# A change to a kernel

A Trainium2 kernel in raw Bass. Each change is traced through the code before it is run; then its result is given, and at the end why.

## The inputs

From the reference program:

~~~python
kernel_name = 'mk_adaln_d1_jaxref_r8_98bcf5'
~~~

The reference program's inputs, by name, type and shape:

~~~text
L0_attn_x: float32 [2, 1024, 128]
L0_attn_c_attn_w: float32 [384, 128]
L0_attn_c_attn_b: float32 [384]
L0_attn_q2l_w: float32 [32, 8]
L0_attn_q2l_b: float32 [32]
L0_attn_kv2l_w: float32 [32, 8]
L0_attn_kv2l_b: float32 [32]
L0_attn_l2o_w: float32 [8, 32]
L0_attn_l2o_b: float32 [8]
L0_attn_wqk_w: float32 [32, 32]
L0_attn_wqk_b: float32 [32]
L0_attn_cproj_w: float32 [128, 128]
L0_attn_cproj_b: float32 [128]
L0_ffn_w_router: float32 [128]
L0_ffn_W1: float32 [128, 512]
L0_ffn_b1: float32 [512]
L0_ffn_W2: float32 [512, 128]
L0_ffn_b2: float32 [128]
L0_c: float32 [2, 128]
L0_wmod: float32 [128, 768]
~~~

## The kernel

This version passes the check below. Parts that the changes do not touch are left out, as marked.

~~~python
from contextlib import ExitStack
import numpy as np
import concourse.bass as bass
from concourse import mybir
F32 = mybir.dt.float32
F32R = mybir.dt.float32r
BF16 = mybir.dt.bfloat16
ACT = mybir.ActivationFunctionType
ALU = mybir.AluOpType
AX = mybir.AxisListType
B, T, C = 2, 1024, 128
H, HD, L = 16, 8, 32
F = 512
KEEP = T // 2
G = 4
NG = H // G
NU = B * NG
NT = T // 128
QD = B * T // 512
FT = F // 128
COMPARES = 3 * NT - 2
SR = 3 * L
NEG = -3.0e38
MASKED = -1.0e30
EPS = 1e-5
HALVES = [1, 0]
CHUNKS = [(ph, q, k, max(0, 128 * k - 512 * q), 512 - max(0, 128 * k - 512 * q))
          for ph, q in enumerate(HALVES) for k in range(4 * (q + 1))]
NC = len(CHUNKS)
DIAG = [n for n, (_, q, k, _, _) in enumerate(CHUNKS) if 128 * k >= 512 * q]
LAST = [max(n for n in range(NC) if CHUNKS[n][0] == ph) for ph in range(2)]
def max_width(i, part):
    return min(512, 128 * (i + 1) - 512 * part)
MAXES = [(ph, i, part, j, max(1, min(G, 512 // max_width(i, part))))
         for ph, q in enumerate(HALVES) for part in range(q, -1, -1) for i in range(4 * q, 4 * q + 4)
         for j in range(0, G, max(1, min(G, 512 // max_width(i, part))))]
NM = len(MAXES)
RING = 3
LAG = 2
FIRST_MAX = 1
ORDER = [0, 1, 3, 2]
LATE = {(NU - 2, 6): [("yT", 0)], (NU - 2, 7): [("x1", 0), ("yT", 1)], (NU - 2, 8): [("x1", 1), ("z", 0)],
# ... lines 43 to 46 left out
TAIL = [("yT", 2), ("norm", 1), ("x1", 2), ("rank", 0), ("yT", 3), ("z", 2), ("x1", 3), ("z", 3),
# ... lines 48 to 50 left out
LATE_BANK = {"yT": (4,) * 4, "x1": (5,) * 4, "zT": (7,) * 4, "router": (4,) * 4,
             "compare": (7,) * 2, "rank": (5,) * 2, "f2": (5, 7, 6, 7)}
F1_BANK = ((4, 5, 7, 4), (5, 7, 4, 5), (0, 1, 2, 3), (0, 1, 2, 3))
MAPS_AT = 2
ROWS_AT = 5
PROJ = [(a, half, rot) for a in range(2) for half in HALVES for rot in range(2)]
JOBS = {(0, 0): ("proj", 0), (0, 1): ("proj", 1), (1, 0): ("proj", 2), (1, 1): ("proj", 3),
# ... lines 58 to 60 left out
ROPE_STEP = {1: (0, 1), 2: (0, 0), 3: (1, 1), 5: (1, 0)}
KH_STEP = {5: 1, 7: 0}
KL_STEP = {6: 1, 8: 0}
STEP_COST, COPY_COST, HIGH_COST, JOB_COST, LATE_COST, BEFORE_COST, MAX_COST = 400, 600, 600, 650, 800, 2000, 90
def plan(t):
    prep, first = t + 2 < NU, FIRST_MAX if t >= 0 else 0
    act = [(G * w + STEP_COST + COPY_COST * (c in COPY_STEP) if t >= 0 else BEFORE_COST) +
           HIGH_COST * (c in KH_STEP and prep) +
           JOB_COST * sum(JOBS.get((c, p), ("norm", 0))[0] != "norm" and prep for p in range(2)) +
           LATE_COST * len(LATE.get((t, c), ())) for c, (_, _, _, _, w) in enumerate(CHUNKS)]
    cost = [max_width(i, part) * n + MAX_COST for _, i, part, _, n in MAXES]
    steps, m, at, phases = [], 0, 0, 0
    for c in range(NC):
        mine = []
        while m < NM and c >= first and at + cost[m] / 2 < sum(cost) * sum(act[first:c + 1]) / sum(act[first:]):
# ... lines 76 to 79 left out
        for left, rest in ((4, [("scores", 0)]), (3, [JOBS.get((c, 0)), ("scores", 1)]),
# ... lines 81 to 83 left out
            mine = mine[share:]
        if phases < 2 and (c == NC - 1 or m > NM_END[phases]):
            order.append(("turn", phases))
            phases += 1
        steps.append(order)
    return steps
COPY_STEP = [(LAST[ph] + LAG + 1) % NC for ph in range(2)]
NM_END = [max(m for m in range(NM) if MAXES[m][0] == ph) + 1 for ph in range(2)]
STEPS = {t: plan(t) for t in range(-1, NU)}
BANKED = {t: [x for order in STEPS[t] for x in order if x[0] not in ("scores", "values")] for t in STEPS}
def adaln_block(nc, d, out):
    with ExitStack() as ctx:
        def sb(name, shape, dt=F32):
            return ctx.enter_context(nc.sbuf_tensor(name, shape, dt))
        def sem(name):
            return ctx.enter_context(nc.semaphore(name))
# ... lines 100 to 113 left out
        ones = sb("ones", [128, 128])
        wsplit = sb("wsplit", [SR, 4, 128], F32R)
        bqk = sb("bqk", [128, 1])
        w2g = sb("w2g", [128, B, FT, C])
# ... lines 118 to 123 left out
        vu = [sb(f"vu{p}", [128, NT, G, 32]) for p in range(2)]
        parts = sb("parts", [128, 4, T], F32R)
        rope = sb("rope", [128, 2, T])
        s8 = sb("s8", [SR, 2, T], F32R)
        probs = sb("probs", [128, RING, G, 512])
        oc = sb("oc", [128, 2, 512])
# ... lines 130 to 146 left out
        with ExitStack() as shared:
            stack = [shared.enter_context(nc.sbuf_tensor(f"stack{p}", [128, 2, 2, G, 512], F32R))
# ... lines 149 to 155 left out
        diag = extra[:, 1282:2818].rearrange("p (r b c) -> p r b c", r=6, b=B)
        wraw = extra[0:SR, 2818:3330].rearrange("p (k m) -> p k m", k=4)
        m8 = extra[:, 3330:3458]
        l2oT, kvrep, kvb = extra[0:L, 3458:3586], extra[0:L, 3586:3714], extra[0:L, 3714:3715]
        whi = parts[0:SR, 0, 0:512].rearrange("p (k m) -> p k m", k=4)
        q8 = stack[1][:].rearrange("p a h j n -> p (a h j n)").rearrange("p (k n) -> p k n", k=4)
        z2 = extra[:, 0:2048].rearrange("p (t c) -> p t c", c=C)
        res = extra[:, 2048:4096].rearrange("p (t c) -> p t c", c=C)
# ... lines 164 to 166 left out
        proc = late[:, 6144:8192].rearrange("p (t c) -> p t c", c=C)
        actT = parts[:].bitcast(F32).rearrange("p k n -> p (k n)").rearrange("p (s f n) -> p s f n", s=2, f=FT)
        fin = late2[:, 4096:6144].rearrange("p (t c) -> p t c", c=C)
        before = [rope[:, n // 2, :].bitcast(BF16)[:, T * (n % 2):T * (n % 2) + T] for n in range(4)] + \
                 [tables[:].bitcast(BF16)[:, T * n:T * n + T] for n in range(4)]
        ps = ctx.enter_context(nc.psum_tensor("ps", [128, 8, 512], F32))
        E = [ps[:, 0:2, :], ps[:, 2:4, :]]
        O = ps[:, 6, :]
        def work(t, kind, n):
            banks = (4, 5, 7) if t >= 0 else (4, 5, 7, 3)
            return banks[BANKED[t].index((kind, n)) % len(banks)]
        FIRST = [("proj", 0), ("proj", 1), ("proj", 4), ("proj", 5), ("wqk", 0), ("proj", 2), ("proj", 3), ("wqk", 1),
                 ("proj", 6), ("proj", 7)]
        first_proj = [n for kind, n in FIRST if kind == "proj"]
        def prep_bank(u, kind, n):
            return (5, 6, 7, 0, 1, 2, 3, 4, 5, 6)[FIRST.index((kind, n))] if u == 0 else work(u - 2, kind, n)
        def proj_count(u, n):
            return 8 * u + (first_proj.index(n) if u == 0 else n) + 1
        def rope_count(u, a, half):
            ph = HALVES.index(half)
            return 4 * u + (2 * ph + a if u == 0 else 2 * a + ph) + 1
        def rope_at(u, a, half):
            n = 512 * (1 - a if u == 0 else half)
            return slice(n, n + 512)
        x_in = [sem(f"x_in{i}") for i in range(QD)]
        mod_in, qkv_in, attn_in, ffn_in, const_in = (sem(n) for n in (
            "mod_in", "qkv_in", "attn_in", "ffn_in", "const_in"))
        memsets = sem("memsets")
        silu_e, silu_done, mod_mm = (sem(n) for n in ("silu_e", "silu_done", "mod_mm"))
        gates_done, gao_done, diag_done, bc_mm, bc_done = (sem(n) for n in (
            "gates_done", "gao_done", "diag_done", "bc_mm", "bc_done"))
        m8_mm, m8_done, yb_mm, yb_done, wo_mm, wo_done = (sem(n) for n in (
            "m8_mm", "m8_done", "yb_mm", "yb_done", "wo_mm", "wo_done"))
        dve_step = sem("dve_step")
        stats, std_done, zn_done, zn_tr, hT_done = (sem(n) for n in (
            "stats", "std_done", "zn_done", "zn_tr", "hT_done"))
        qk_mm, qkH_done, qkL_done, v_mm, v_done = (sem(n) for n in (
            "qk_mm", "qkH_done", "qkL_done", "v_mm", "v_done"))
        wsplit_done, xadd_done, w2g_done = (sem(n) for n in ("wsplit_done", "xadd_done", "w2g_done"))
        q8_out, s8_in = [sem(f"q8_out{b}") for b in range(B)], sem("s8_in")
        proj_mm, proj_ev, rope_done, rope_step = (sem(n) for n in ("proj_mm", "proj_ev", "rope_done", "rope_step"))
        wqk_mm, qH_done, qL_done, kH_done, kL_done = (sem(n) for n in (
            "wqk_mm", "qH_done", "qL_done", "kH_done", "kL_done"))
        keys_in, queries_in = ([sem(f"{name}{h}") for h in range(2)] for name in ("keys_in", "queries_in"))
        row_in, vu_done = [sem(f"row_in{h}") for h in range(2)], sem("vu_done")
        tails, tails_in = sem("tails"), sem("tails_in")
        max_mm, max_done, nm_step, nm_done, nm_tr, nmT_done = (sem(n) for n in (
            "max_mm", "max_done", "nm_step", "nm_done", "nm_tr", "nmT_done"))
        score_mm, exp_done, sel_done, pv_mm, o_done = (sem(n) for n in (
            "score_mm", "exp_done", "sel_done", "pv_mm", "o_done"))
        o_tr, ynat_done, yT_mm, yT_done, x1_mm, x1_done = (sem(n) for n in (
            "o_tr", "ynat_done", "yT_mm", "yT_done", "x1_mm", "x1_done"))
        stats2, std2, z2_done, zT_mm, h2T_done, sc_mm, srow_done = (sem(n) for n in (
            "stats2", "std2", "z2_done", "zT_mm", "h2T_done", "sc_mm", "srow_done"))
        f1_mm, gelu_done, f2_mm, proc_done, res_step, res_done = (sem(n) for n in (
            "f1_mm", "gelu_done", "f2_mm", "proc_done", "res_step", "res_done"))
        scol_mm = sem("scol_mm")
        scol_done, gt_done, rank_mm, sig_done, wsel_done, fin_done, out_done = (sem(n) for n in (
            "scol_done", "gt_done", "rank_mm", "sig_done", "wsel_done", "fin_done", "out_done"))
        scratch = nc.dram_tensor("q8_scratch", [128, 4, B * T], F32, kind="Internal").ap()
        block = ctx.enter_context(nc.Block())
        CA, SA, CB, SBC, GA, GAO, GB, GBC, GBS, GB2 = range(10)
        ROWS = [GA, GAO, GB, GBC, GBS, GB2]
        BQ, BK, QB, QRB, KB, KRB, WB, LOB, CPB, B2 = range(10)
        B1 = 10
        @block.sync
        def _(sp):
            xd = d["x"].rearrange("b (t p) c -> p (b t) c", p=128)
            for i in range(QD):
                sp.dma_start(xs[:, 4 * i:4 * i + 4, :], xd[:, 4 * i:4 * i + 4, :]).then_inc(x_in[i], 16)
                if i == 0:
                    sp.dma_start(consts[:], d["consts"]).then_inc(const_in, 16)
            sp.dma_start(tables[:], d["tables"]).then_inc(attn_in, 16)
            for b in range(B):
                sp.dma_start(w2g[:, b], d["w2"]).then_inc(ffn_in, 16)
            def load_s8(u):
                b, g = (u // NG, u % NG)
                for s, part in enumerate((0, 1, 0)):
                    src = scratch[g * 32:(g + 1) * 32, part::2, b * T:(b + 1) * T]
                    if u == 0:
                        src = q8[0:32, part::2, 0:T].bitcast(F32)
                    sp.dma_start(s8[s * 32:(s + 1) * 32, :, :].bitcast(F32), src).then_inc(s8_in, 16)
            for b in range(B):
                sp.wait_ge(qkH_done, 4 * (b + 1))
                sp.wait_ge(qkL_done, 4 * (b + 1))
                if b == 0:
                    load_s8(0)
                sp.dma_start(scratch[:, :, b * T:(b + 1) * T],
                             q8[:, :, b * T:(b + 1) * T].bitcast(F32)).then_inc(q8_out[b], 16)
            def load_half(u, half):
                n, ph = slice(512 * half, 512 * half + 512), HALVES.index(half)
                for done in (qH_done, qL_done, kH_done, kL_done):
                    sp.wait_ge(done, 2 * u + ph + 1)
                if u >= 2:
                    sp.wait_ge(score_mm, 2 * (NC * (u - 2) + LAST[ph] + 1))
                for a, rows, landed in ((1, (2, 2, 3), keys_in), (0, (0, 1, 0), queries_in)):
                    for s, part in enumerate(rows):
                        sp.dma_start(stack[u % 2][s * 32:(s + 1) * 32, a, half].bitcast(F32),
                                     parts[:, part, n].bitcast(F32)).then_inc(landed[half], 16)
            for t in range(-2, NU):
                if t == -2:
                    load_half(0, HALVES[0])
                    sp.wait_ge(q8_out[0], 16)
                if t + 3 < NU:
                    sp.wait_ge(proj_mm, 8 * (t + 3))
                    load_s8(t + 3)
                for half in HALVES:
                    if t + 2 < NU and (t > -2 or half != HALVES[0]):
                        load_half(t + 2, half)
                if t == -2:
                    sp.wait_ge(s8_in, 96)
                    sp.wait_ge(q8_out[1], 16)
                    sp.wait_ge(tails, 2)
                    sp.dma_start(stack[1][SR:128].bitcast(F32), stack[0][SR:128].bitcast(F32)).then_inc(tails_in, 16)
            od = out.rearrange("b (t p) c -> p (b t) c", p=128)
            for k, i in enumerate(ORDER):
                sp.wait_ge(fin_done, 4 * (k + 1))
                sp.dma_start(od[:, 4 * i:4 * i + 4, :], fin[:, 4 * i:4 * i + 4, :]).then_inc(out_done, 16)
            sp.wait_ge(out_done, 16 * QD)
        @block.scalar
        def _(act):
            act.dma_start(extra[:, 0:770], d["mod"]).then_inc(mod_in, 16)
            act.dma_start(extra[:, 770:1282], d["qkv"]).then_inc(qkv_in, 16)
            act.dma_start(wraw, d["wlat"]).then_inc(attn_in, 16)
            act.dma_start(weights[:], d["weights"]).then_inc(attn_in, 16)
            act.dma_start(extra[0:L, 3458:3715], d["vmap"]).then_inc(attn_in, 16)
            act.wait_ge(mod_in, 16)
            nc.scalar.activation(sig[:, 0:B], cT, ACT.Exp, scale=-1.0).then_inc(silu_e, 1)
            act.wait_ge(memsets, 1)
            def deviation(i):
                act.wait_ge(stats, 4 * (i + 1))
                nc.scalar.activation(std[:, 4 * i:4 * i + 4], mv[:, 4 * i:4 * i + 4, 1], ACT.Sqrt,
                                     bias=epsc[:, 0:1]).then_inc(std_done, 1)
            deviation(0)
            deviation(1)
            def qk_high(i, a):
                act.wait_ge(qk_mm, 2 * i + a + 1)
                nc.scalar.activation(q8[:, 2 * a, 512 * i:512 * i + 512], ps[:, 2 + a, :], ACT.Identity,
                                     bias=cols[:, BQ + a:BQ + a + 1]).then_inc(qkH_done, 1)
# ... lines 306 to 319 left out
            def projected(t, n):
                a, half, rot = PROJ[n]
                u, ph = t + 2, HALVES.index(half)
                act.wait_ge(proj_mm, proj_count(u, n))
                if u == 0 and n in (2, 3):
                    act.wait_ge(wqk_mm, 1)
                if u == 0 and n in (6, 7):
                    act.wait_ge(kH_done, 1)
                    act.wait_ge(kL_done, 1)
                if a == 0 and u > 0:
                    last_k = 2 if u == 1 else 2 * u - 1 + ph
                    act.wait_ge(kH_done, last_k)
                    act.wait_ge(kL_done, last_k)
                if a == 1 and u > 0:
                    act.wait_ge(wqk_mm, 2 * u + ph + 1)
                bias = cols[:, QB + 2 * a + rot:QB + 2 * a + rot + 1]
                nc.scalar.activation(rope[:, rot, rope_at(u, a, half)], ps[:, prep_bank(u, "proj", n), :], ACT.Identity,
                                     bias=bias).then_inc(proj_ev, 1)
            def q_high(t, ph):
                u, half = t + 2, HALVES[ph]
                act.wait_ge(wqk_mm, 2 * u + ph + 1)
                if u >= 1:
                    act.wait_ge(queries_in[half], 48 * u)
                nc.scalar.activation(parts[:, 0, 512 * half:512 * half + 512], ps[:, prep_bank(u, "wqk", ph), :],
                                     ACT.Identity, bias=bqk[:, 0:1]).then_inc(qH_done, 1)
            def k_high(t, half):
                u = t + 2
                act.wait_ge(rope_done, rope_count(u, 1, half))
                if u >= 1:
                    act.wait_ge(keys_in[half], 48 * u)
                nc.scalar.copy(parts[:, 2, 512 * half:512 * half + 512],
                               rope[:, 0, rope_at(u, 1, half)]).then_inc(kH_done, 1)
            def exps(t, c, pair):
                _, q, k, off, w = CHUNKS[c]
                act.wait_ge(score_mm, 2 * NC * t + 2 * c + pair + 1)
                if NC * t + c >= RING:
                    act.wait_ge(pv_mm, NC * t + c - RING + 1)
                nc.scalar.activation(probs[:, c % RING, 2 * pair:2 * pair + 2, 0:w], E[pair][:, :, 0:w],
                                     ACT.Exp).then_inc(exp_done, 1)
            def turned(v, ph):
                act.wait_ge(nm_tr, 2 * v + ph + 1)
                half = HALVES[ph]
                if v >= 1:
                    act.wait_ge(row_in[half], 16 * v)
                nc.scalar.copy(nmT[half], ps[0:8 * G, work(v - 1, "turn", ph), 0:128]).then_inc(nmT_done, 1)
                act.wait_ge(nmT_done, 2 * v + ph + 1)
                if v == 0:
                    act.wait_ge(tails_in, 16)
                if v >= 2:
                    act.wait_ge(score_mm, 2 * (NC * (v - 2) + LAST[ph] + 1))
                act.dma_start(stack[v % 2][SR:SR + 2, 0, half].bitcast(F32).rearrange("p j n -> p (j n)"),
                              nmT[half]).then_inc(row_in[half], 16)
            def o_copy(t, ph):
                q = HALVES[ph]
                act.wait_ge(pv_mm, NC * t + LAST[ph] + 1)
                if t >= 1:
                    act.wait_ge(o_tr, 2 * (t - 1) + ph + 1)
                nc.scalar.copy(oc[:, q], O).then_inc(o_done, 1)
            def late(kind, k):
# ... lines 379 to 388 left out
                                         bias=epsc[:, 0:1]).then_inc(std2, 1)
                elif kind == "zT":
                    act.wait_ge(zT_mm, k + 1)
                    act.wait_ge(score_mm, 2 * NC * (NU - 1))
                    nc.scalar.activation(h2T[:, n5], ps[:, LATE_BANK["zT"][k], :], ACT.Identity,
                                         bias=gate[:, SBC, b:b + 1], scale=gate[:, CB, b:b + 1]).then_inc(h2T_done, 1)
                elif kind == "router":
                    act.wait_ge(sc_mm, k + 1)
                    nc.scalar.copy(srow[:, n5], ps[:, LATE_BANK["router"][k], :]).then_inc(srow_done, 1)
                elif kind == "weights":
                    act.wait_ge(scol_done, k + 1)
                    nc.scalar.activation(sig[:, NT * k:NT * k + NT], scol[:, NT * k:NT * k + NT], ACT.Exp,
                                         scale=-1.0).then_inc(sig_done, 1)
                elif kind == "gelu":
                    for h in range(2):
                        act.wait_ge(keys_in[h], 48 * NU)
                        act.wait_ge(queries_in[h], 48 * NU)
                    for f in range(FT):
                        act.wait_ge(f1_mm, FT * k + f + 1)
                        if k >= 2:
                            act.wait_ge(f2_mm, k - 1)
                        nc.scalar.activation(actT[:, s, f, :], ps[:, F1_BANK[k][f], :], ACT.Gelu_apprx_tanh,
                                             bias=cols[:, B1 + f:B1 + f + 1]).then_inc(gelu_done, 1)
            def diagonals():
                act.wait_ge(gao_done, 1)
                for n, which in enumerate(ROWS):
                    for b in range(B):
                        ins = nc.scalar.activation(diag[:, n, b, :], ident, ACT.Copy, scale=gate[:, which, b:b + 1])
                ins.then_inc(diag_done, 1)
            def rows_out(n):
                act.wait_ge(bc_mm, n + 1)
                nc.scalar.copy(bc[:].rearrange("p r b c -> p (r b c)")[:, 512 * n:512 * n + 512],
                               ps[:, n, :]).then_inc(bc_done, 1)
            act.wait_ge(attn_in, 64)
            for kind, n in FIRST:
                if kind == "proj":
                    projected(-2, n)
                else:
                    q_high(-2, n)
                if (kind, n) in (("wqk", 0), ("proj", 7)):
                    k_high(-2, 1 if kind == "wqk" else 0)
            for t in range(-1, NU):
                for c in range(NC):
                    if t == -1 and c == MAPS_AT + 2:
                        diagonals()
                    if t == -1 and c - ROWS_AT in range(3):
                        rows_out(c - ROWS_AT)
                    for kind, n in STEPS[t][c]:
                        if kind == "scores" and t >= 0:
                            exps(t, c, n)
                            if n == 0 and c == COPY_STEP[0]:
                                o_copy(t, 0)
                            if n == 0 and c == COPY_STEP[1] and t >= 1:
                                o_copy(t - 1, 1)
                        elif kind == "proj" and t + 2 < NU:
                            projected(t, n)
                        elif kind == "wqk" and t + 2 < NU:
                            q_high(t, n)
                        elif kind == "turn" and 0 <= t + 1 < NU:
                            turned(t + 1, n)
                    if c in KH_STEP and t + 2 < NU:
                        k_high(t, KH_STEP[c])
                    for kind, k in LATE.get((t, c), ()):
                        late(kind, k)
            for kind, k in TAIL:
                if kind == "norm":
# ... lines 455 to 458 left out
        def _(pool):
            nc.gpsimd.memset(stack[0][SR:128].bitcast(F32), 0.0).then_inc(tails, 1)
            pool.wait_ge(tails, 1)
            nc.gpsimd.memset(stack[0][SR:SR + 2, 1].bitcast(F32), 1.0).then_inc(tails, 1)
            pool.wait_ge(tails, 2)
            def rotate(t, a, half):
                u = t + 2
                n, before_this = 512 * half, 4 * (u - 1) + 2 * a + HALVES.index(half)
                for rot, table in ((0, cosT), (1, sinT)):
                    pool.wait_ge(proj_ev, 8 * u + PROJ.index((a, half, rot)) + 1)
                    r = rope[:, rot, n:n + 512]
                    nc.gpsimd.tensor_tensor(r, r, table[:, n:n + 512], ALU.mult).then_inc(rope_step, 1)
                pool.wait_ge(rope_step, 2 * before_this + 2)
                nc.gpsimd.tensor_tensor(rope[:, 0, n:n + 512], rope[:, 0, n:n + 512], rope[:, 1, n:n + 512],
                                        ALU.add).then_inc(rope_done, 1)
            def k_low(t, half):
                u = t + 2
                pool.wait_ge(kH_done, 2 * u + HALVES.index(half) + 1)
                n = slice(512 * half, 512 * half + 512)
                nc.gpsimd.tensor_tensor(parts[:, 3, n], rope[:, 0, n], parts[:, 2, n].bitcast(F32),
                                        ALU.subtract).then_inc(kL_done, 1)
            def residual(k):
                i = ORDER[k]
                b = i // 2
                q = slice(4 * i, 4 * i + 4)
                pool.wait_ge(z2_done, k + 1)
                nc.gpsimd.tensor_tensor(res[:, q, :], z2[:, q, :], bc[:, 3, b:b + 1, :].to_broadcast([128, 4, C]),
                                        ALU.mult).then_inc(res_step, 1)
                pool.wait_ge(res_step, 2 * k + 1)
                nc.gpsimd.tensor_tensor(res[:, q, :], res[:, q, :], xs[:, q, :], ALU.add).then_inc(res_step, 1)
                pool.wait_ge(res_step, 2 * k + 2)
                nc.gpsimd.tensor_tensor(res[:, q, :], res[:, q, :], bc[:, 4, b:b + 1, :].to_broadcast([128, 4, C]),
                                        ALU.add).then_inc(res_done, 1)
            def constants(b):
                pool.wait_ge(bc_done, 3)
                pool.wait_ge(zn_done, QD)
                nc.gpsimd.tensor_tensor(xs[:, NT * b:NT * b + NT, :], xs[:, NT * b:NT * b + NT, :],
                                        bc[:, 1, b:b + 1, :].to_broadcast([128, NT, C]), ALU.add).then_inc(xadd_done, 1)
                pool.wait_ge(ffn_in, 32)
                nc.gpsimd.tensor_tensor(w2g[:, b], w2g[:, b], bc[:, 2, b:b + 1, :].to_broadcast([128, FT, C]),
                                        ALU.mult).then_inc(w2g_done, 1)
            pool.wait_ge(attn_in, 64)
            for t in range(-2, NU):
                for c in range(NC):
                    if t >= 0 and c in DIAG:
                        pool.wait_ge(exp_done, 2 * NC * t + 2 * c + 2)
                        p = probs[:, c % RING, :, 0:128]
                        nc.gpsimd.affine_select(out=p, in_=p, compare_op=ALU.is_ge, fill=0.0, base=0,
                                                pattern=[[0, G], [1, 128]], channel_multiplier=-1).then_inc(sel_done, 1)
                    if 1 <= t <= B and c == NC - 1:
                        constants(t - 1)
                    if -1 <= t and t + 2 < NU:
# ... lines 511 to 520 left out
        def _(dve):
            chain = [0]
            def then(ins):
                chain[0] += 1
                ins.then_inc(dve_step, 1)
                dve.wait_ge(dve_step, chain[0])
# ... lines 527 to 529 left out
            for p in range(2):
                nc.vector.memset(pm[p][:], NEG).then_inc(memsets, 1)
                then(nc.vector.memset(vu[p][:], 0.0))
                nc.vector.memset(vu[p][:, :, :, HD:HD + 1], 1.0).then_inc(memsets, 1)
            def norm_stats(i, done):
                for n in range(4 * i, 4 * i + 4):
                    ins = nc.vector.bn_stats(bst[:, n, :], xs[:, n, :])
                then(ins)
                for n in range(4 * i, 4 * i + 4):
                    nc.vector.bn_aggr(mv[:, n, :], bst[:, n, :]).then_inc(done, 1)
            def normalise(i, dst):
                then(nc.vector.reciprocal(rstd[:, 4 * i:4 * i + 4], std[:, 4 * i:4 * i + 4]))
                for n in range(4 * i, 4 * i + 4):
                    ins = nc.vector.tensor_scalar(dst[:, n, :], xs[:, n, :], mv[:, n, 0:1], rstd[:, n:n + 1],
                                                  ALU.subtract, ALU.mult)
                return ins
            def normalise_first(i):
                dve.wait_ge(std_done, i + 1)
                normalise(i, zn).then_inc(zn_done, 1)
# ... lines 549 to 567 left out
            def qk_low(i, a):
                dve.wait_ge(qkH_done, 2 * i + a + 1)
                n = slice(512 * i, 512 * i + 512)
                nc.vector.scalar_tensor_tensor(out=q8[:, 2 * a + 1, n], in0=ps[:, 2 + a, :],
                                               scalar=cols[:, BQ + a:BQ + a + 1], in1=q8[:, 2 * a, n].bitcast(F32),
                                               op0=ALU.add, op1=ALU.subtract).then_inc(qkL_done, 1)
            def v_copy(i):
                dve.wait_ge(v_mm, i + 1)
                nc.vector.tensor_tensor(vnat[:, 4 * i:4 * i + 4, :], ps[:, 4, :].rearrange("p (t c) -> p t c", c=C),
                                        bvb.rearrange("p (o c) -> p o c", o=1).to_broadcast([128, 4, C]),
                                        ALU.add).then_inc(v_done, 1)
            dve.wait_ge(const_in, 16)
            for i in range(QD):
# ... lines 581 to 583 left out
                if i == 1:
                    dve.wait_ge(attn_in, 64)
                    then(nc.vector.tensor_copy(whi, wraw))
                    nc.vector.tensor_copy(wsplit[0:64], wraw[0:64]).then_inc(wsplit_done, 1)
                    nc.vector.tensor_tensor(wsplit[64:SR], wraw[64:SR], whi[64:SR].bitcast(F32),
                                            ALU.subtract).then_inc(wsplit_done, 1)
                    nc.vector.tensor_scalar(wqk, wqk, float(L) ** -0.5, None, ALU.mult).then_inc(wsplit_done, 1)
# ... lines 591 to 594 left out
            def gates():
                for src, dst in ((2, GA), (5, GB)):
                    g = modc[:, src, :]
                    then(nc.vector.tensor_scalar(sig[:, 8:10], g, 0.25, None, ALU.max))
                    then(nc.vector.scalar_tensor_tensor(out=sig[:, 10:12], in0=g, scalar=-1.0, in1=sig[:, 8:10],
                                                        op0=ALU.mult, op1=ALU.max))
                    then(nc.vector.tensor_scalar(sig[:, 12:14], g, 0.0, 2.0, ALU.is_ge, ALU.mult))
                    then(nc.vector.scalar_tensor_tensor(out=gate[:, dst, :], in0=sig[:, 12:14], scalar=-1.0,
                                                        in1=sig[:, 10:12], op0=ALU.add, op1=ALU.mult))
                then(nc.vector.tensor_tensor(gate[:, GBC, :], gate[:, GB, :], gate[:, CB, :], ALU.mult))
                then(nc.vector.tensor_tensor(gate[:, GBS, :], gate[:, GB, :], gate[:, SBC, :], ALU.mult))
                then(nc.vector.tensor_scalar(gate[:, GB2, :], gate[:, GB, :], cols[:, B2:B2 + 1], None, ALU.mult))
            def output_map():
                dve.wait_ge(m8_mm, 1)
                nc.vector.tensor_tensor(m8, ps[:, 6, 0:128], blockd, ALU.mult).then_inc(m8_done, 1)
                dve.wait_ge(yb_mm, 1)
                nc.vector.tensor_tensor(yb[:, 0:1], ps[:, 2, 0:1], cols[:, LOB:LOB + 1], ALU.add).then_inc(yb_done, 1)
            def output_constant():
                dve.wait_ge(yb_mm, 2)
                then(nc.vector.tensor_tensor(yb[:, 1:2], ps[:, 2, 1:2], cols[:, CPB:CPB + 1], ALU.add))
                nc.vector.tensor_scalar(gate[:, GAO, :], gate[:, GA, :], yb[:, 1:2], None,
                                        ALU.mult).then_inc(gao_done, 1)
            def output_map_gated():
                dve.wait_ge(wo_mm, 1)
                dve.wait_ge(bc_done, 3)
                for b in range(B):
                    ins = nc.vector.tensor_tensor(woT[:, b, :], ps[:, 6, 128:256], bc[:, 0, b, :], ALU.mult)
                ins.then_inc(wo_done, 1)
            def q_low(t, ph):
                u, half = t + 2, HALVES[ph]
                dve.wait_ge(qH_done, 2 * u + ph + 1)
                n = slice(512 * half, 512 * half + 512)
                nc.vector.scalar_tensor_tensor(out=parts[:, 1, n], in0=ps[:, prep_bank(u, "wqk", ph), :],
                                               scalar=bqk[:, 0:1], in1=parts[:, 0, n].bitcast(F32),
                                               op0=ALU.add, op1=ALU.subtract).then_inc(qL_done, 1)
            def row_max(t, m):
                _, i, part, j, heads = MAXES[m]
                v, w = t + 1, max_width(i, part)
                dve.wait_ge(max_mm, NM * v + m + 1)
                nc.vector.tensor_reduce(pm[v % 2][:, i // 4, i % 4, j:j + heads, part],
                                        ps[:, work(t, "max", m), 0:heads * w].rearrange("p (j n) -> p j n", n=w), AX.X,
                                        ALU.max).then_inc(max_done, 1)
            def row_minima(v, ph):
                half, n = HALVES[ph], 2 * v + ph
                dve.wait_ge(max_done, NM * v + NM_END[ph])
                if n >= 1:
                    dve.wait_ge(nm_tr, n)
                nc.vector.tensor_reduce(nm[:, half].rearrange("p j i -> p i j"), pm[v % 2][:, half], AX.X, ALU.max,
                                        negate=True).then_inc(nm_step, 1)
                dve.wait_ge(nm_step, 2 * n + 1)
                nc.vector.tensor_copy(nms[:, half, 0], nm[:, half]).then_inc(nm_step, 1)
                dve.wait_ge(nm_step, 2 * n + 2)
                nc.vector.tensor_tensor(nms[:, half, 1], nm[:, half], nms[:, half, 0].bitcast(F32),
                                        ALU.subtract).then_inc(nm_done, 1)
            def load_values(v):
                b, g = v // NG, v % NG
                if v >= 2:
                    dve.wait_ge(pv_mm, NC * (v - 1))
                nc.vector.tensor_copy(
                    vu[v % 2][:, :, :, 0:HD],
                    vnat[:, NT * b:NT * b + NT, G * HD * g:G * HD * (g + 1)].rearrange(
                        "p t (j e) -> p t j e", e=HD)).then_inc(vu_done, 1)
            def norm(t, ph):
                b, g, q = t // NG, t % NG, HALVES[ph]
                dve.wait_ge(o_tr, 2 * t + ph + 1)
                o = ps[:, work(min(t + ph, NU - 1), "norm", ph), :].rearrange("p (n c) -> p n c", c=32)
                rec = recd[:, ph, :].rearrange("p (n o) -> p n o", o=1)
                then(nc.vector.reciprocal(rec, o[:, :, HD:HD + 1]))
                t0 = NT * b + 4 * q
                nc.vector.tensor_tensor(
                    ynat[:, t0:t0 + 4, G * HD * g:G * HD * (g + 1)].rearrange("p t (j e) -> p t j e", e=HD),
                    o[:, :, 0:HD].rearrange("p (t j) e -> p t j e", j=G),
                    rec.rearrange("p (t j) o -> p t j o", j=G).to_broadcast([128, 4, G, HD]),
                    ALU.mult).then_inc(ynat_done, 1)
            def compare(b):
                S = srow[:, T * b:T * b + T]
# ... lines 671 to 675 left out
                else:
                    for done in (qH_done, qL_done, kH_done, kL_done, rope_done):
                        dve.wait_ge(done, 4 * NU if done is rope_done else 2 * NU)
                dve.wait_ge(scol_done, b + 1)
                if b:
# ... lines 681 to 738 left out
            def rotate_first(a, half):
                n = 512 * half
                for rot, table in ((0, cosT), (1, sinT)):
                    dve.wait_ge(proj_ev, proj_count(0, PROJ.index((a, half, rot))))
                    r = rope[:, rot, rope_at(0, a, half)]
                    ins = nc.vector.tensor_tensor(r, r, table[:, n:n + 512], ALU.mult)
                then(ins)
                plain, rotated = (rope[:, rot, rope_at(0, a, half)] for rot in range(2))
                nc.vector.tensor_tensor(plain, plain, rotated, ALU.add).then_inc(rope_done, 1)
            def k_low_first(half):
                dve.wait_ge(kH_done, HALVES.index(half) + 1)
                n = slice(512 * half, 512 * half + 512)
                nc.vector.tensor_tensor(parts[:, 3, n], rope[:, 0, rope_at(0, 1, half)], parts[:, 2, n].bitcast(F32),
                                        ALU.subtract).then_inc(kL_done, 1)
            rotate_first(0, 1)
            rotate_first(1, 1)
# ... lines 755 to 760 left out
            for t in range(-1, NU):
                v = t + 1
                for c in range(NC):
                    if t == -1 and c == MAPS_AT:
                        gates()
# ... lines 766 to 772 left out
                    for kind, n in STEPS[t][c]:
                        if kind == "max" and 0 <= v < NU:
                            row_max(t, n)
                            if n + 1 in NM_END:
                                row_minima(v, NM_END.index(n + 1))
                        elif kind == "wqk" and t + 2 < NU:
                            q_low(t, n)
# ... lines 780 to 789 left out
        def _(pe):
            mm = nc.tensor.matmul
            def transposes(i):
                pe.wait_ge(zn_done, i + 1)
                if i >= 2:
                    pe.wait_ge(hT_done, i - 1)
                for n in range(4):
                    ins = nc.tensor.transpose(ps[:, i % 2, 128 * n:128 * n + 128], zn[:, 4 * i + n, :], ident)
                ins.then_inc(zn_tr, 1)
# ... lines 799 to 822 left out
            def value_map():
                mm(ps[:, 6, 0:128], l2oT, kvrep, start=True, stop=True).then_inc(m8_mm, 1)
                mm(ps[:, 2, 0:1], l2oT, kvb, start=True, stop=True).then_inc(yb_mm, 1)
            def output_map():
                pe.wait_ge(yb_done, 1)
                mm(ps[:, 2, 1:2], cpT, yb[:, 0:1], start=True, stop=True).then_inc(yb_mm, 1)
                pe.wait_ge(m8_done, 1)
                mm(ps[:, 6, 128:256], m8, cpT, start=True, stop=True).then_inc(wo_mm, 1)
            def rows(n):
                pe.wait_ge(diag_done, 1)
                mm(ps[:, n, :], ones[:], diag.rearrange("p r b c -> p (r b c)")[:, 512 * n:512 * n + 512], start=True,
                   stop=True).then_inc(bc_mm, 1)
            last = {}
            def bank_free(kind, n, u, t=None, bank=None):
                bank = work(t, kind, n) if bank is None else bank
                content_read(bank)
                last[bank] = (kind, n, u)
                return ps[:, bank, :]
            def content_read(bank):
                if bank in last:
# ... lines 843 to 845 left out
                    elif before_kind == "wqk":
                        pe.wait_ge(qH_done, 2 * v + m + 1)
                        pe.wait_ge(qL_done, 2 * v + m + 1)
                    elif before_kind == "turn":
                        pe.wait_ge(nmT_done, 2 * v + m + 1)
# ... lines 851 to 870 left out
            def project(t, n):
                a, half, rot = PROJ[n]
                u = t + 2
                if n == 0:
                    pe.wait_ge(s8_in, 48 * (u + 1))
                mm(bank_free("proj", n, u, bank=prep_bank(u, "proj", n)), wsplit[:, 2 * a + rot, :],
                   s8[:, a, 512 * half:512 * half + 512], start=True, stop=True).then_inc(proj_mm, 1)
            def map_q(t, ph):
                u, half = t + 2, HALVES[ph]
                pe.wait_ge(rope_done, rope_count(u, 0, half))
                mm(bank_free("wqk", ph, u, bank=prep_bank(u, "wqk", ph)), wqk, rope[:, 0, rope_at(u, 0, half)],
                   start=True, stop=True).then_inc(wqk_mm, 1)
            def max_scores(t, m):
                ph, i, part, j0, heads = MAXES[m]
                v, w = t + 1, max_width(i, part)
                st = stack[v % 2]
                k0 = 512 * part
                diagonal = k0 + w == 128 * (i + 1)
                pe.wait_ge(keys_in[part], 48 * (v + 1))
                pe.wait_ge(queries_in[HALVES[ph]], 48 * (v + 1))
                bank = bank_free("max", m, v, t)[:, 0:heads * w].rearrange("p (j n) -> p j n", n=w)
                for j in range(heads):
                    ins = mm(bank[:, j, :], st[0:SR, 0, i // 4, j0 + j, 128 * (i % 4):128 * (i % 4) + 128],
                             st[0:SR, 1, part, j0 + j, 0:w],
                             start=True, stop=not diagonal, skip_group_check=True)
                if diagonal:
                    ins = mm(bank[:, :, w - 128:w], identb[:],
                             maskb[:].rearrange("p (o n) -> p o n", o=1).to_broadcast([128, heads, 128]),
                             start=False, stop=True, skip_group_check=True)
                ins.then_inc(max_mm, 1)
            def turn(v, ph):
                pe.wait_ge(nm_done, 2 * v + ph + 1)
                bank = bank_free("turn", ph, v, v - 1)
                nc.tensor.transpose(bank[0:8 * G, 0:128],
                                    nms[:, HALVES[ph]].bitcast(F32).rearrange("p s j i -> p (s j i)"),
                                    ident).then_inc(nm_tr, 1)
            def scores(t, c, pair):
                _, q, k, off, w = CHUNKS[c]
                st = stack[t % 2]
                if NC * t + c >= 1:
                    pe.wait_ge(exp_done, 2 * NC * t + 2 * (c - 1) + pair + 1)
                for n in range(2):
                    j = 2 * pair + n
                    ins = mm(E[pair][:, n, 0:w], st[:, 1, k // 4, j, 128 * (k % 4):128 * (k % 4) + 128],
                             st[:, 0, q, j, off:512], start=True, stop=True)
                ins.then_inc(score_mm, 1)
            def values(t, c):
                ph, q, k, off, w = CHUNKS[c]
                if c in DIAG:
                    pe.wait_ge(sel_done, len(DIAG) * t + DIAG.index(c) + 1)
                else:
                    pe.wait_ge(exp_done, 2 * NC * t + 2 * c + 2)
                if k == 0 and 2 * t + ph > 0:
                    pe.wait_ge(o_done, 2 * t + ph)
                for j in range(G):
                    ins = mm(O[32 * j:32 * j + 32, off:512], vu[t % 2][:, k, j, :], probs[:, c % RING, j, 0:w],
                             start=(k == 0), stop=(c in LAST), skip_group_check=True)
                ins.then_inc(pv_mm, 1)
            def norm(t, ph):
                pe.wait_ge(o_done, 2 * t + ph + 1)
                bank = bank_free("norm", ph, t, min(t + ph, NU - 1))
                for n in range(4):
                    ins = nc.tensor.transpose(bank[:, 128 * n:128 * n + 128],
                                              oc[:, HALVES[ph], 128 * n:128 * n + 128], ident)
                ins.then_inc(o_tr, 1)
            def late(kind, k):
# ... lines 937 to 940 left out
                if kind == "yT":
                    pe.wait_ge(ynat_done, 2 * (NG * b + NG - 1) + HALVES.index(i % 2) + 1)
                    for n in range(4):
                        ins = nc.tensor.transpose(bank[:, 128 * n:128 * n + 128], ynat[:, 4 * i + n, :], ident)
# ... lines 945 to 966 left out
                elif kind == "f1":
                    if k >= 2:
                        pe.wait_ge(exp_done, 2 * NC * NU)
                    for f in range(FT):
                        mm(bank_free("f1", k, f, bank=F1_BANK[k][f]), w1[:, 128 * f:128 * f + 128], h2T[:, n5],
# ... lines 972 to 997 left out
            for t in range(-1, NU):
                for c in range(NC):
                    if t == -1 and c == MAPS_AT:
                        value_map()
                    if t == -1 and c == MAPS_AT + 1:
                        output_map()
                    if t == -1 and c - ROWS_AT in range(3):
                        rows(c - ROWS_AT)
                    if t == 0 and c == 0:
                        pe.wait_ge(bc_done, 3)
                        content_read(3)
                        pe.wait_ge(wo_done, 1)
                    if c in (0, LAST[0] + 1) and t >= 0:
                        pe.wait_ge(row_in[HALVES[CHUNKS[c][0]]], 16 * (t + 1))
                    if c == 0 and t >= 0:
                        pe.wait_ge(tails_in, 16)
                        pe.wait_ge(vu_done, t + 1)
                    for kind, n in STEPS[t][c]:
# ... lines 1016 to 1019 left out
                        elif kind == "values" and c < LAG and t >= 1:
                            values(t - 1, NC + c - LAG)
                        elif kind == "max" and 0 <= t + 1 < NU:
                            if t == -1 and n == 0:
# ... lines 1024 to 1033 left out
                    for kind, k in LATE.get((t, c), ()):
                        late(kind, k)
            for c in range(NC - LAG, NC):
                values(NU - 1, c)
            for kind, k in TAIL:
# ... lines 1039 to 1042 left out
def lay_out(i):
# ... lines 1044 to 1053 left out
    cols[:, 7] = np.tile(f["L0_attn_l2o_b"], H)
# ... lines 1055 to 1059 left out
    for j in range(G):
        for k, w in enumerate((f["L0_attn_q2l_w"], f["L0_attn_q2l_w"][swap],
                               f["L0_attn_kv2l_w"], f["L0_attn_kv2l_w"][swap])):
            wlat[:, j, :, k, :, j] = w.T
# ... lines 1064 to 1072 left out
    return {
# ... lines 1074 to 1077 left out
        "qkv": np.concatenate([wc.T, blockd], 1),
        "wlat": wlat.reshape(SR, 4, 128),
        "weights": np.concatenate([wqk.reshape(128, 128), f["L0_attn_cproj_w"].T, tri,
                                   np.broadcast_to(f["L0_ffn_w_router"][:, None], (C, 128)), f["L0_ffn_W1"]], 1),
        "vmap": np.concatenate([np.tile(f["L0_attn_l2o_w"].T, (1, H)), np.tile(f["L0_attn_kv2l_w"], (1, H)),
# ... lines 1083 to 1085 left out
def kernel(**inputs):
# ... lines 1087 to 1090 left out
    for name, a in lay_out(inputs).items():
        a = np.ascontiguousarray(a)
        arrays[f"in_{name}"] = a
        d[name] = nc.dram_tensor(f"in_{name}", a.shape, mybir.dt.from_np(a.dtype), kind="ExternalInput").ap()
    out = nc.dram_tensor("out_x", (B, T, C), F32, kind="ExternalOutput").ap()
# ... lines 1096 to 1099 left out
~~~

## The check

Each version is built for the chip and then run in the instruction-level simulator with its race detector on. The run must end, and the outputs must be finite and agree with the reference within bounds. A version can fail by a data race, a semaphore race, a deadlock, NaN or inf, wrong values, a read of memory that it has not written, or a refusal by the build. The simulator fills memory that was never written with NaN and refuses most reads of bytes that still belong to an earlier tile. The race detector takes semaphore waits and drains, with what follows from them, as order. Queue order serves between TensorE's matmuls and transposes, except in the row-tile case below; on another engine it does not order a compute instruction's write after an earlier compute instruction's read, whatever the distance. It also counts as data races, when nothing orders them, two engines on one PSUM bank and 32-partition quadrant, reads included; two matmuls from different row tiles of one tiling mode into one bank and quadrant; and two Pool instructions in which different Q7 cores both read or both write the same 16 partitions, the cores being counted from each operand's start partition. A wait on an engine's compute instruction covers its earlier compute instructions. Most reads of SBUF or PSUM bytes last written under another tensor's name are refused, padding included.

## Change 1, to the kernel above

~~~diff
--- before.py
+++ after.py
@@ -208,6 +208,7 @@
         wqk_mm, qH_done, qL_done, kH_done, kL_done = (sem(n) for n in (
             "wqk_mm", "qH_done", "qL_done", "kH_done", "kL_done"))
         keys_in, queries_in = ([sem(f"{name}{h}") for h in range(2)] for name in ("keys_in", "queries_in"))
+        q_staged, k_staged = ([sem(f"{name}{h}") for h in range(2)] for name in ("q_staged", "k_staged"))
         row_in, vu_done = [sem(f"row_in{h}") for h in range(2)], sem("vu_done")
         tails, tails_in = sem("tails"), sem("tails_in")
         max_mm, max_done, nm_step, nm_done, nm_tr, nmT_done = (sem(n) for n in (
@@ -224,6 +225,7 @@
         scol_done, gt_done, rank_mm, sig_done, wsel_done, fin_done, out_done = (sem(n) for n in (
             "scol_done", "gt_done", "rank_mm", "sig_done", "wsel_done", "fin_done", "out_done"))
         scratch = nc.dram_tensor("q8_scratch", [128, 4, B * T], F32, kind="Internal").ap()
+        staged = nc.dram_tensor("operands", [2, 2, 2, SR, G * 512], F32, kind="Internal").ap()
         block = ctx.enter_context(nc.Block())
         CA, SA, CB, SBC, GA, GAO, GB, GBC, GBS, GB2 = range(10)
         ROWS = [GA, GAO, GB, GBC, GBS, GB2]
@@ -253,31 +255,56 @@
                     load_s8(0)
                 sp.dma_start(scratch[:, :, b * T:(b + 1) * T],
                              q8[:, :, b * T:(b + 1) * T].bitcast(F32)).then_inc(q8_out[b], 16)
-            def load_half(u, half):
+            def stage(u, a, half):
                 n, ph = slice(512 * half, 512 * half + 512), HALVES.index(half)
-                for done in (qH_done, qL_done, kH_done, kL_done):
+                for done in ((qH_done, qL_done), (kH_done, kL_done))[a]:
                     sp.wait_ge(done, 2 * u + ph + 1)
                 if u >= 2:
-                    sp.wait_ge(score_mm, 2 * (NC * (u - 2) + LAST[ph] + 1))
-                for a, rows, landed in ((1, (2, 2, 3), keys_in), (0, (0, 1, 0), queries_in)):
-                    for s, part in enumerate(rows):
-                        sp.dma_start(stack[u % 2][s * 32:(s + 1) * 32, a, half].bitcast(F32),
-                                     parts[:, part, n].bitcast(F32)).then_inc(landed[half], 16)
-            for t in range(-2, NU):
-                if t == -2:
-                    load_half(0, HALVES[0])
-                    sp.wait_ge(q8_out[0], 16)
-                if t + 3 < NU:
-                    sp.wait_ge(proj_mm, 8 * (t + 3))
-                    load_s8(t + 3)
+                    sp.wait_ge((queries_in, keys_in)[a][half], 16 * (u - 1))
+                landed = (q_staged, k_staged)[a][half]
+                rows = staged[u % 2, a, half].rearrange("(s l) (j n) -> s (l j) n", s=3, j=G)
+                sp.dma_start(rows[a:a + 2].rearrange("s p n -> p s n"),
+                             parts[:, 2 * a:2 * a + 2, n].bitcast(F32)).then_inc(landed, 16)
+                sp.dma_start(rows[2 - 2 * a], parts[:, 2 * a, n].bitcast(F32)).then_inc(landed, 16)
+            def load_keys(u, half):
+                sp.wait_ge(k_staged[half], 32 * (u + 1))
+                if u >= 2:
+                    sp.wait_ge(score_mm, 2 * (NC * (u - 2) + LAST[HALVES.index(half)] + 1))
+                sp.dma_start(stack[u % 2][0:SR, 1, half].bitcast(F32).rearrange("p j n -> p (j n)"),
+                             staged[u % 2, 1, half]).then_inc(keys_in[half], 16)
+            def load_first_queries(u, half):
+                sp.wait_ge(q_staged[half], 32 * (u + 1))
+                sp.dma_start(stack[u % 2][0:SR, 0, half].bitcast(F32).rearrange("p j n -> p (j n)"),
+                             staged[u % 2, 0, half]).then_inc(queries_in[half], 16)
+            stage(0, 0, 1)
+            stage(0, 1, 1)
+            sp.wait_ge(q8_out[0], 16)
+            sp.wait_ge(proj_mm, 8)
+            load_s8(1)
+            load_first_queries(0, 1)
+            load_keys(0, 1)
+            stage(0, 0, 0)
+            stage(0, 1, 0)
+            load_first_queries(0, 0)
+            load_keys(0, 0)
+            sp.wait_ge(s8_in, 96)
+            sp.wait_ge(q8_out[1], 16)
+            sp.wait_ge(tails, 2)
+            sp.dma_start(stack[1][SR:128].bitcast(F32), stack[0][SR:128].bitcast(F32)).then_inc(tails_in, 16)
+            for u in range(1, NU):
                 for half in HALVES:
-                    if t + 2 < NU and (t > -2 or half != HALVES[0]):
-                        load_half(t + 2, half)
-                if t == -2:
-                    sp.wait_ge(s8_in, 96)
-                    sp.wait_ge(q8_out[1], 16)
-                    sp.wait_ge(tails, 2)
-                    sp.dma_start(stack[1][SR:128].bitcast(F32), stack[0][SR:128].bitcast(F32)).then_inc(tails_in, 16)
+                    stage(u, 0, half)
+                if u + 1 < NU:
+                    sp.wait_ge(proj_mm, 8 * (u + 1))
+                    if u == NG - 1:
+                        sp.wait_ge(q8_out[1], 16)
+                    load_s8(u + 1)
+                for half in HALVES:
+                    stage(u, 1, half)
+                for half in HALVES:
+                    if u == 1:
+                        load_first_queries(u, half)
+                    load_keys(u, half)
             od = out.rearrange("b (t p) c -> p (b t) c", p=128)
             for k, i in enumerate(ORDER):
                 sp.wait_ge(fin_done, 4 * (k + 1))
@@ -339,14 +366,14 @@
                 u, half = t + 2, HALVES[ph]
                 act.wait_ge(wqk_mm, 2 * u + ph + 1)
                 if u >= 1:
-                    act.wait_ge(queries_in[half], 48 * u)
+                    act.wait_ge(q_staged[half], 32 * u)
                 nc.scalar.activation(parts[:, 0, 512 * half:512 * half + 512], ps[:, prep_bank(u, "wqk", ph), :],
                                      ACT.Identity, bias=bqk[:, 0:1]).then_inc(qH_done, 1)
             def k_high(t, half):
                 u = t + 2
                 act.wait_ge(rope_done, rope_count(u, 1, half))
                 if u >= 1:
-                    act.wait_ge(keys_in[half], 48 * u)
+                    act.wait_ge(k_staged[half], 32 * u)
                 nc.scalar.copy(parts[:, 2, 512 * half:512 * half + 512],
                                rope[:, 0, rope_at(u, 1, half)]).then_inc(kH_done, 1)
             def exps(t, c, pair):
@@ -356,6 +383,12 @@
                     act.wait_ge(pv_mm, NC * t + c - RING + 1)
                 nc.scalar.activation(probs[:, c % RING, 2 * pair:2 * pair + 2, 0:w], E[pair][:, :, 0:w],
                                      ACT.Exp).then_inc(exp_done, 1)
+            def load_queries(u, ph):
+                half = HALVES[ph]
+                act.wait_ge(q_staged[half], 32 * (u + 1))
+                act.wait_ge(score_mm, 2 * (NC * (u - 2) + LAST[ph] + 1))
+                act.dma_start(stack[u % 2][0:SR, 0, half].bitcast(F32).rearrange("p j n -> p (j n)"),
+                              staged[u % 2, 0, half]).then_inc(queries_in[half], 16)
             def turned(v, ph):
                 act.wait_ge(nm_tr, 2 * v + ph + 1)
                 half = HALVES[ph]
@@ -401,8 +434,8 @@
                                          scale=-1.0).then_inc(sig_done, 1)
                 elif kind == "gelu":
                     for h in range(2):
-                        act.wait_ge(keys_in[h], 48 * NU)
-                        act.wait_ge(queries_in[h], 48 * NU)
+                        act.wait_ge(k_staged[h], 32 * NU)
+                        act.wait_ge(q_staged[h], 32 * NU)
                     for f in range(FT):
                         act.wait_ge(f1_mm, FT * k + f + 1)
                         if k >= 2:
@@ -436,6 +469,8 @@
                     for kind, n in STEPS[t][c]:
                         if kind == "scores" and t >= 0:
                             exps(t, c, n)
+                            if n == 1 and c in LAST and t + 2 < NU:
+                                load_queries(t + 2, LAST.index(c))
                             if n == 0 and c == COPY_STEP[0]:
                                 o_copy(t, 0)
                             if n == 0 and c == COPY_STEP[1] and t >= 1:
@@ -886,8 +921,8 @@
                 st = stack[v % 2]
                 k0 = 512 * part
                 diagonal = k0 + w == 128 * (i + 1)
-                pe.wait_ge(keys_in[part], 48 * (v + 1))
-                pe.wait_ge(queries_in[HALVES[ph]], 48 * (v + 1))
+                pe.wait_ge(keys_in[part], 16 * (v + 1))
+                pe.wait_ge(queries_in[HALVES[ph]], 16 * (v + 1))
                 bank = bank_free("max", m, v, t)[:, 0:heads * w].rearrange("p (j n) -> p j n", n=w)
                 for j in range(heads):
                     ins = mm(bank[:, j, :], st[0:SR, 0, i // 4, j0 + j, 128 * (i % 4):128 * (i % 4) + 128],
~~~

### Trace

1. Hunks in order.
   - Semaphores: adds `q_staged[h]` and `k_staged[h]`.
   - DRAM: adds `staged` [2,2,2,96,2048] F32.
   - SP: `load_half` becomes `stage` (parts to DRAM, two DMAs, +32), `load_keys` and `load_first_queries` (DRAM to stack, +16). The SP loop is rewritten.
   - ACT: `q_high` and `k_high` wait on the staged semaphores, `load_queries` is new, gelu waits 32*NU, and a call is added after `exps(t, c, 1)` for c in LAST.
   - PE: `max_scores` waits 16*(v+1) instead of 48*(v+1).

2. Constants. NU = 8 and NC = 12. LAST = [7, 11]. Half 1 is phase 0 and half 0 is phase 1.

3. Layout. Formerly a [128,512] source filled a [32,4,512] destination, so parts partition p equals 4l+j. In `rows`, l has stride 2048 and j has stride 512, so (l j) merges at stride 512 and gives the same order. For a=0, `rows[0:2]` takes parts 0,1 and `rows[2]` takes part 0, which was (0,1,0). For a=1, `rows[1:3]` takes parts 2,3 and `rows[0]` takes part 2, which was (2,2,3). Each DMA pair has equal shapes, [128,2,512] and [128,512]; the loads are [96,2048] on both sides, all F32. Every access steps SBUF partitions in dim 0 only. The values are the same.

4. Are DRAM bytes read before they land? `load_keys` waits `k_staged >= 32*(u+1)` and the query loads wait for the same count on `q_staged`. Each stage adds 16+16, so the count is full. The next stage's increments need `qH_done` or `kH_done` of u+1, and that ACT write waits for 32*(u+1) first. No later increment can fill the count, so this closes.

5. Are parts overwritten during staging? `q_high` waits `q_staged >= 32*u` and `k_high` waits `k_staged >= 32*u`. DVE `q_low` follows `qH_done`, and Pool `k_low` follows `kH_done`. Gelu waits 256 = 32*8, the exact total, before writing `actT` over parts.

6. Staged slot reuse. At u=2, `stage` waits `(queries_in, keys_in)[a][half] >= 16`, which is load 0; at u=7 it waits 96, which is load 5. That is sound only if load u-1 cannot increment before load u-2 lands. The Trainium skill's DMA page warns that two DMAs in flight on one semaphore can fill a count together, and gives no completion order per issuing engine.

7. The old `q_high` wait on `queries_in` is gone. Could load 1 of half 0 be in flight with load 0?
   - `load_first_queries(1, 0)` follows `stage(1,1,0)`, which needs `kH_done >= 4`, that is ACT `k_high(-1, 0)` at c=7.
   - Max costs are 6110 + 9632 + 6110 = 21852, with NM_END[0] = 27 at 15742.
   - ACT costs at t=-1 total 24000 + 1200 + 6500 = 31700. The ten jobs all fall by c=7, since k_high at c=7 needs the rope and the a=1 projections wait for `wqk_mm`. Through c=7 the sum is 23700.
   - The limit is 16337. Max 27 passes with 15742+301, and max 28 fails with 16344+301. With m = 28 > 27, `("turn", 0)` is appended in c=7. Some lines of `plan` are left out, but the printed condition fixes this count if they advance m and at.

8. In ACT's chunk 7, `turned(0, 0)` comes from STEPS and so precedes `k_high(-1, 0)`. It waits `nm_tr >= 1`. PE's turn follows max 27 (ph 1), which waits `queries_in[0] >= 16`, and max 11 onward, which waits `keys_in[0] >= 16`. Max 0 covers both half-1 semaphores. Every first load has therefore landed before SP issues any load 1, and the suspicion closes.

9. Later query loads. ACT issues load u at t=u-2 after `score_mm` of c=7 or c=11.
   - PE has by then run max 0 of v=u-1, waiting `queries_in[1] >= 16*u`.
   - For half 0, phase 1 starts near 72% of the maxima, around chunk 8 or 9 and before c=11, waiting `queries_in[0] >= 16*u`.
   - So load u-1 landed first, including where the issuer changes from SP (u=1) to ACT (u=2).

10. Later key loads. `load_keys(u, half)` waits for `score_mm` of t=u-2 at LAST[phase]. PE has then waited `keys_in` for v=u-1. Key half 0 serves both query halves, and its index LAST[1]=11 covers both. Key half 1 serves chunks 4-7, and LAST[0]=7 covers them. These waits also protect the stack from overwrite.

11. First use of stack[1], which `q8` aliases. SP waits `s8_in 96`, `q8_out[0]` and `q8_out[1]` before the loop over u=1, so all q8 readers through DMA have landed. Rows 96-127 come from the tails DMA and `turned`; the new loads touch 0:96 only. `load_s8(1)` follows `q8_out[0]` and `proj_mm 8`. `load_s8(4)` follows the `q8_out[1]` wait.

12. Deadlock at the start? SP waits `proj_mm 8` before loading the first operands. PE's first projections depend on kH/kL and rope, whose producers precede any max, not on `keys_in`. `turned(0,0)` needs `tails_in`, whose DMA needs only unit-0 stages and s8 load 1. No cycle.

13. Deadlock in the middle? At t=0, c=7, ACT waits `q_staged[1] >= 96`. SP needs `qH_done, qL_done >= 5`, from `q_high(0, 0)`, which is before c=7 since the a=1 projections depend on it. SP's iteration u=1 finished on t=-1 work. At t=5, u=7, SP's preceding `load_keys(6, 0)` needs t=4's last scores, already issued. At c=11 the half-0 stage is likewise met. `load_s8(u+1)` before `stage(u,1)` needs all unit-u projections, produced without those keys. No cycle.

14. Counts at the end. Queries get loads 0,1 from SP and 2..7 from ACT, `t + 2 < NU`. Keys get 0..7 from SP. PE's last wait is 128 = 16*8. Late buffers over the stack follow PE work that already waited on the last loads. `compare` and `late` are partly left out, and nothing is assumed of them.

15. Forecast. No fault is found. The riskiest access is the half-0 query load of unit 1, sharing `queries_in[0]` with unit 0's. It is closed by `turned` waiting `nm_tr` ahead of `k_high` in ACT's chunk 7. The version is expected to pass, with residual risk in that narrow schedule-dependent ordering.

Verdict before the run: it passes the check (chance of passing: 77 in 100).

### Result

The version passed the check. It also gave the right result on a Trainium2 chip.

## Why change 1 passed

A near version deadlocked:

~~~text
DeadlockException: Deadlock detected!
simulate(): machine quiescent with 29 timeline(s) still parked — deadlock:
  core 0 I-115: parked on SemWait { wait: SyncWait { sync_type: semaphore, id: 148, ant_name: Some("kH_done"), wait_mode: sem_ge_imm, wait_value: Some(4), wait_reg: None }, receive_overhead_ns: 0 }
  core 0 I-1565: parked on SemWait { wait: SyncWait { sync_type: semaphore, id: 148, ant_name: Some("kH_done"), wait_mode: sem_ge_imm, wait_value: Some(4), wait_reg: None }, receive_overhead_ns: 35 }
[cut]
~~~

From that version to this one:

~~~diff
--- before.py
+++ after.py
@@ -288,4 +288,8 @@
             load_first_queries(0, 0)
             load_keys(0, 0)
+            sp.wait_ge(s8_in, 96)
+            sp.wait_ge(q8_out[1], 16)
+            sp.wait_ge(tails, 2)
+            sp.dma_start(stack[1][SR:128].bitcast(F32), stack[0][SR:128].bitcast(F32)).then_inc(tails_in, 16)
             for u in range(1, NU):
                 for half in HALVES:
@@ -302,8 +306,4 @@
                         load_first_queries(u, half)
                     load_keys(u, half)
-                if u == 1:
-                    sp.wait_ge(q8_out[1], 16)
-                    sp.wait_ge(tails, 2)
-                    sp.dma_start(stack[1][SR:128].bitcast(F32), stack[0][SR:128].bitcast(F32)).then_inc(tails_in, 16)
             od = out.rearrange("b (t p) c -> p (b t) c", p=128)
             for k, i in enumerate(ORDER):
~~~

The easiest break is the position of the tails copy on the SP queue. On ACT, `turned(0, 0)` executes `act.wait_ge(tails_in, 16)`. By the printed costs, `("turn", 0)` falls in chunk 7 of t=-1. Steps run before `if c in KH_STEP`, so `turned(0, 0)` precedes `k_high(-1, 0)`, whose increment makes `kH_done` 4.

SP needs that 4 in `stage(1, 1, 0)` (2*1+1+1). This version issues `stack[1][SR:128]` from `stack[0][SR:128]` before `for u in range(1, NU)`. Its waits (`s8_in` 96, `q8_out[1]` 16, `tails` 2) do not need `turned`.

The near version issued it at the end of the u=1 trip, behind `stage(1, 1, 0)`. That gives a cycle: SP waits for `kH_done` 4, ACT's `k_high` sits behind `turned`, and `turned` waits for `tails_in` from SP. The message shows I-115 and I-1565 parked on `kH_done` with value 4. One of them is likely SP's `stage`; the message names neither engine, and its rest is cut.

The deciding rule comes from the code: each engine's block meets its waits in program order. The shared counts also hold. Any load of unit 1 follows `kH_done` 4, hence `nm_tr` 1, hence PE's waits for all four unit-0 loads.

The trace in hindsight. The forecast was right. Step 12, with step 8's ACT order, decides it, though the trace ranked the shared `queries_in[0]` count as riskiest.

Step 9, "around chunk 8 or 9": with the jobs done by chunk 7, the t>=0 costs give 21064/28384 of 21852, about 16217, above 15742+301. Phase 1 starts in chunk 7, still before c=11.

Step 12, "needs only unit-0 stages and s8 load 1": the copy also waits `q8_out[1]` 16 and `tails` 2.

Steps 7 and 8 infer the left-out part of `JOBS` and assume left-out `plan` lines. The near version's stall on `kH_done` 4 supports their order. Step 14's remark on late buffers rests partly on left-out lines; the pass settles it for the simulator, and the chip gave the right result.

To carry over. When a DMA queue is rewritten, place each one-time copy before any wait whose producer sits, in its own engine's order, behind a wait for that copy. Check the chunk in which a planned step falls to learn that order.
